# A change to a kernel

A Trainium2 kernel in raw Bass. Each change is traced through the code before it is run; then its result is given, and at the end why.

## The inputs

From the reference program:

~~~python
kernel_name = 'mk_hybrid_d2_jaxref_r8_120c12'
~~~

The reference program's inputs, by name, type and shape:

~~~text
L0_attn_a_x: float32 [16, 256, 128]
L0_attn_a_conv1_w: float32 [512, 1, 5]
L0_attn_a_conv1_b: float32 [512]
L0_attn_a_conv2_w: float32 [128, 4, 5]
L0_attn_a_conv2_b: float32 [128]
L0_attn_a_ln0_g: float32 [128]
L0_attn_a_ln0_b: float32 [128]
L0_attn_a_Wq: float32 [4, 128, 128]
L0_attn_a_bq: float32 [4, 128]
L0_attn_a_Wk: float32 [4, 128, 128]
L0_attn_a_bk: float32 [4, 128]
L0_attn_a_Wv: float32 [4, 128, 128]
L0_attn_a_bv: float32 [4, 128]
L0_attn_a_lnA_g: float32 [4, 128]
L0_attn_a_lnA_b: float32 [4, 128]
L0_attn_a_W1: float32 [128, 512]
L0_attn_a_b1: float32 [512]
L0_attn_a_W2: float32 [512, 128]
L0_attn_a_b2: float32 [128]
L0_attn_a_ln2_g: float32 [128]
L0_attn_a_ln2_b: float32 [128]
L0_attn_b_w_qkv: float32 [384, 128]
L0_attn_b_w_proj: float32 [128, 128]
L0_ffn_router_w: float32 [8, 128]
L0_ffn_router_b: float32 [8]
L0_ffn_expert_w: float32 [8, 128, 128]
L0_ffn_expert_b: float32 [8, 128]
L1_attn_a_Wqkv: float32 [128, 384]
L1_attn_a_bqkv: float32 [384]
L1_attn_a_Wo: float32 [128, 128]
L1_attn_a_bo: float32 [128]
L1_attn_b_Wqkv: float32 [384, 128]
L1_attn_b_bqkv: float32 [384]
L1_attn_b_Wo: float32 [128, 128]
L1_attn_b_bo: float32 [128]
L1_attn_b_wq: float32 [8]
L1_attn_b_wk: float32 [8]
L1_ffn_gamma: float32 [128]
L1_ffn_beta: float32 [128]
L1_ffn_Wr: float32 [128, 8]
L1_ffn_br: float32 [8]
L1_ffn_W1: float32 [8, 128, 512]
L1_ffn_b1: float32 [8, 512]
L1_ffn_W2: float32 [8, 512, 128]
L1_ffn_b2: float32 [8, 128]
~~~

## The kernel

This version passes the check below. Parts that the changes do not touch are left out, as marked.

~~~python
from collections import namedtuple
from contextlib import ExitStack
import numpy as np
import concourse.bass as bass
from concourse import mybir
F32 = mybir.dt.float32
BF16 = mybir.dt.bfloat16
U32 = mybir.dt.uint32
I32 = mybir.dt.int32
ALU = mybir.AluOpType
ACT = mybir.ActivationFunctionType
AX = mybir.AxisListType
P = 128
B = 16
N = 256
NT = N // P
C = 128
NH = 16
HD = C // NH
RW = 32
# ... lines 21 to 33 left out
SLOTS = 2 * P
MOST = HALF * P // SLOTS
TILES = 2 * MOST + E - 1
GY = 6
ROWS = TILES * SLOTS
FETCHED = 3
GR = 4
GROUPS = HALF // GR
def semaphores(nc, ctx, prefix, names):
    sems = {n: nc.alloc_semaphore(f"{prefix}_{n}") for n in names.split()}
# ... lines 44 to 59 left out
def spread(ap, n):
    return ap.unsqueeze(len(ap.shape)).broadcast_to([*ap.shape, n])
def column(t, l):
    return t[:, :].rearrange("p (l o) -> p l o", o=1)[:, l, :]
def conv_phase(nc, g):
# ... lines 65 to 73 left out
    QG = P // RW
    SETS = NG // QG
    RING = 3
    with ExitStack() as ctx:
# ... lines 78 to 87 left out
        w2 = sb("w2", [P, NG, 3, RW])
        wr = sb("wr", [P, NG, RW])
# ... lines 90 to 104 left out
        HT, ident, PS = g["HT"], g["ident"], g["PS"]
# ... lines 106 to 121 left out
        def _(sp):
# ... lines 123 to 147 left out
        def _(pool):
# ... lines 149 to 186 left out
        def _(v):
            def expand():
                v.wait_ge(s["w"], first)
                n = NG * NT * MULT
                v.tensor_tensor(w1[0:KR - 1, :, :].rearrange("p g (k c) -> p (g k) c", c=GC), spread(v1[0:KR - 1, :], GC),
                                m1[0:KR - 1, :].unsqueeze(1).broadcast_to([KR - 1, n, GC]), ALU.mult).then_inc(s["w1"], 1)
                n = NG * 3 * NT
                v.tensor_tensor(w2[:, :, :, :].rearrange("p g d (k c) -> p (g d k) c", c=GC), spread(v2[:, :], GC),
                                m2[:, :].unsqueeze(1).broadcast_to([P, n, GC]), ALU.mult).then_inc(s["w2"], 1)
# ... lines 196 to 260 left out
        def _(pe):
# ... lines 262 to 280 left out
            def conv2(i, k):
# ... lines 282 to 286 left out
                for q in range(QG):
                    pe.matmul(bank_y[RW * q:RW * (q + 1), k * n:(k + 1) * n], lhsT=wr[0:KR, QG * k + q, :],
                              rhs=windows(i, QG * k + q), start=True, stop=False, skip_group_check=True)
                for d in range(3):
                    for q in range(QG):
                        last = pe.matmul(bank_y[RW * q:RW * (q + 1), k * n:(k + 1) * n], lhsT=w2[:, QG * k + q, d, :],
# ... lines 293 to 325 left out
        def _(act):
# ... lines 327 to 358 left out
def linear_phase(nc, g):
    U = 4
    K = B * L
    with ExitStack() as ctx:
        s = semaphores(nc, ctx, "la", "zero pkv pq kv q k qs ks kcs ksum kmean km kvm kvbd kv2 kv2s den dens z qc qsn out yz y "
                                      "stats mv ve nm rstd shift un unt h blank late rows")
# ... lines 365 to 392 left out
        HT, ident, PS = g["HT"], g["ident"], g["PS"]
# ... lines 394 to 398 left out
        def rows(i, stored):
            return HT[:, i // (U * L) * U + i % U, :] if stored else h[:, i % U, :]
        def source(i):
            return rows(i, layer(i) == 0)
        def target(i):
            return rows(i, layer(i) == L - 1)
        @block.sync
        def _(sp):
# ... lines 407 to 411 left out
            for u in range(PARTS):
                rows = g["xs"][u].rearrange("(k p f) c -> k p (f c)", p=P, f=SLOTS // P)
                for k in range(TILES):
                    sp.dma_start(rows[k], blank[:, :]).then_inc(s["rows"], 16)
            for k in range(TILES):
                some = slice(k * SLOTS, (k + 1) * SLOTS)
                sp.dma_start(g["xs_back"][some, :], g["blank_rows"][some, :]).then_inc(s["rows"], 16)
            sp.wait_ge(s["late"], 16 * (len(g["late_loads"]) + 1))
            sp.wait_ge(s["rows"], 16 * (PARTS + 1) * TILES)
        @block.gpsimd
        def _(pool):
# ... lines 423 to 449 left out
        def _(v):
# ... lines 451 to 462 left out
            def take_kv(i):
                u = i % U
                bias = g["bkv"][:, layer(i), :].unsqueeze(1).broadcast_to([P, NT, 2 * C])
# ... lines 466 to 516 left out
        def _(pe):
# ... lines 518 to 555 left out
            def values(i):
# ... lines 557 to 560 left out
                for t in range(NT):
                    part, tok = A[u][:, t * C:(t + 1) * C], slice(t * P, (t + 1) * P)
# ... lines 563 to 587 left out
        def _(act):
# ... lines 589 to 645 left out
def ffn_phase(nc, g):
    U = 2
    steps = B // U
    with ExitStack() as ctx:
# ... lines 650 to 662 left out
        X, HT, ident, PS = g["X"], g["HT"], g["ident"], g["PS"]
# ... lines 664 to 668 left out
        gain = g["ln2_g"][:, :].unsqueeze(1).broadcast_to([P, U * NT, C])
        shift = g["ln2_b"][:, :].unsqueeze(1).broadcast_to([P, U * NT, C])
# ... lines 671 to 680 left out
        def _(pool):
# ... lines 682 to 698 left out
        def _(v):
# ... lines 700 to 727 left out
        def _(pe):
# ... lines 729 to 756 left out
        def _(act):
            act.preload_act_table_set("gelu_and_others")
            act.activation(g["identb"][:, :], ident[:, :], ACT.Copy)
            act.activation(g["trib"][:, :], g["tri"][:, 0, 0:P], ACT.Copy)
# ... lines 761 to 779 left out
def moe0_phase(nc, g, name):
# ... lines 781 to 786 left out
    with ExitStack() as ctx:
# ... lines 788 to 809 left out
        X, ident, PS = g["X"], g["ident"], g["PS"]
# ... lines 811 to 814 left out
        first = g["first"][:, :].unsqueeze(1).broadcast_to([P, U * NT, E])
# ... lines 816 to 823 left out
        def _(pool):
# ... lines 825 to 858 left out
        def _(v):
# ... lines 860 to 869 left out
            def prepare(i, par, add_last_bias=lambda: None, beside=lambda k: None):
# ... lines 871 to 886 left out
                bias = g["rb0"][:, :].unsqueeze(1).broadcast_to([P, NT, E])
# ... lines 888 to 954 left out
        def _(pe):
# ... lines 956 to 984 left out
                for u in range(U):
                    if b == 0:
                        finished(pe, s["acc"], ((i * NT + h) * EB - 1) * U + u)
                    else:
                        finished(pe, s["side"], ((i * NT + h - 1) * U + u + 1) * EB - 1)
                    pe.matmul(Y[u][:, b, :], lhsT=rT[:, par, u, h * P:(h + 1) * P],
                              rhs=g["ew0"][:, EB * b:EB * (b + 1), :], start=True, stop=True).then_inc(s["all"], 1)
            def prepare(i, par):
                turn_r(i, par)
                prepare_logits(i, par)
                products(i, par, 0, 0)
                turn_hot(i, par)
                products(i, par, 0, 1)
            def step(i, par, ahead):
                prepare_bias(i)
                if ahead:
                    turn_r(i + 1, 1 - par)
                products(i, par, 1, 0)
                if ahead:
                    prepare_logits(i + 1, 1 - par)
                products(i, par, 1, 1)
                if ahead:
                    products(i + 1, 1 - par, 0, 0)
                    turn_hot(i + 1, 1 - par)
                    products(i + 1, 1 - par, 0, 1)
            rounds(prepare, step)
        @block.scalar
        def _(act):
            def prepare_r(i):
                finished(act, s["rt"], i - 1)
                act.wait_ge(s["shift"], i + 1)
                for u in range(U):
                    for h in range(NT):
                        last = act.activation(r[:, u, h, :], xv[:, i, u, h, :], ACT.Identity, bias=shift[:, u, h:h + 1],
                                              scale=rstd[:, u, h:h + 1])
                last.then_inc(s["r"], 1)
            def prepare_rT(i, par):
                act.wait_ge(s["rt"], i + 1)
                for u in range(U):
                    last = act.activation(rT[:, par, u, :], T[u][:, 0:N], ACT.Copy)
                last.then_inc(s["rT"], 1)
            def prepare_exp(i):
                act.wait_ge(s["d"], i + 1)
                act.activation(dd[:, :, :, :], dd[:, :, :, :], ACT.Exp).then_inc(s["ex"], 1)
            def prepare_wsT(i):
                act.wait_ge(s["wst"], i + 1)
                finished(act, s["bias"], i - 1)
                for u in range(U):
                    last = act.activation(wsT[:, u, :], T[u][0:E, 0:N], ACT.Copy)
                last.then_inc(s["wsT"], 1)
            def prepare(i, par):
                prepare_r(i)
                prepare_rT(i, par)
                prepare_r(i + 1)
                prepare_exp(i)
                prepare_wsT(i)
            def weigh(i, par, h):
                for u in range(U):
                    act.wait_ge(s["all"], ((i * NT + h) * 2 + 1) * U + u + 1)
                    for e in range(EB):
                        act.activation(side[:, par, e, u, h, :], Y[u][:, 1, e * C:(e + 1) * C], ACT.Copy,
                                       scale=hot[:, par, u, h, EB + e:EB + e + 1]).then_inc(s["side"], 1)
            def step(i, par, ahead):
                act.wait_ge(s["ws"], i + 1)
                finished(act, s["added"], i - 2)
                weigh(i, par, 0)
                if ahead:
                    prepare_rT(i + 1, 1 - par)
                    prepare_exp(i + 1)
                weigh(i, par, 1)
                if ahead:
                    prepare_wsT(i + 1)
                if i + 2 < steps:
                    prepare_r(i + 2)
            rounds(prepare, step)
Routing = namedtuple("Routing", "s s1 s2 pos te tef clear consts stats aggr root residual scaled turn_rows take_rows "
                                "logits biased choose exps count ranks place scatter")
def attention_phase(nc, g, name, scale=1.0, norm_eps=None, weights=False, bias=False, causal=False, keep_max=False,
                    deflate=False, route=None, tail=False, table=False):
    G = 4
# ... lines 1065 to 1071 stand in the diff
    if keep_max:
        AHEAD0, AHEAD1, AHEAD2 = 4, 3, 2
        NSB, EXPS = 3, 1
        if causal:
            AT = {"rt": 0, "rT": 1, "minus1": 0, "turn1": 2, "take1": 4, "oT1": 3, "qkv": 4, "raw": 4,
                  "ot": 6, "y": 7, "minus0": 11, "turns": 8, "kT": 9, "qT": 9, "yt": 10, "yT": 10,
                  "oT0": 13, "proj": 12, "turn0": 13, "take0": 14, "x": 12, "stats": 5, "aggr": 9,
                  "rstd": 11, "r": 12, "newton": 0, "unit": 1, "wn": 2, "hi": 3, "lo": 3, "sq": 7,
                  "ss": 9, "affine": 10, "root": 13}
        else:
            AT = {"rt": 0, "rT": 0, "minus1": 0, "turn1": 2, "take1": 2, "oT1": 3, "qkv": 4, "raw": 5,
                  "ot": 6, "y": 6, "minus0": 11, "turns": 9, "kT": 8, "qT": 8, "yt": 10, "yT": 10,
                  "oT0": 13, "proj": 12, "turn0": 13, "take0": 13, "x": 13, "stats": 10, "aggr": 10,
                  "rstd": 9, "r": 9, "newton": 0, "unit": 1, "wn": 1, "hi": 2, "lo": 1, "sq": 5,
                  "ss": 7, "affine": 8, "root": 14}
    else:
        AHEAD0, AHEAD1, AHEAD2 = 3, 2, 1
        NSB, EXPS = 4, 2
        AT = {"vsq": 0, "stats": 2, "aggr": 3, "rstd": 5, "vv": 2, "r": 9, "oT1": 1, "ot": 5, "y": 4,
              "rt": 8, "rT": 8, "yv": 5, "qkv": 9, "raw": 5, "dot": 10, "yd": 10, "sq": 10,
              "turns": 13, "qT": 14, "kT": 14, "oT0": 12, "yt": 14, "yT": 14, "ss": 13, "affine": 12,
              "proj": 15, "x": 15, "root": 0, "newton": 3, "unit": 5, "hi": 5, "lo": 6}
    GROUP_AT = 3
    EARLY = 4 if keep_max else 0
    UNIT_AT = {2 * i + 3: i for i in range(GROUPS)}
    LAST_UNIT = 2 * GROUPS + 1
    CHOICE_AT = {(LAST_UNIT + 1, 3): 0, (LAST_UNIT + 1, 6): 1, (LAST_UNIT + 1, 9): 2, (LAST_UNIT + 1, 12): 3}
    TAIL_AT = {((0, 1, 2, 4, 6, 8)[i // 3], 3 + 5 * (i % 3)): i for i in range(HALF)}
    n_prob = NT * N - (P if causal else 0)
    SEG = 3 if causal else NT
    seg_len = P if causal else N
    with ExitStack() as ctx:
        s = semaphores(nc, ctx, name, "zero consts stats mv vareps rstd r rt rT qkv0 qkv1 raw0 raw sq ss sse ln root nwa "
                                      "nwb nwc rn unit wn hi lo kt qt kT qT top mx seg nhi0 nhi1 nlo0 nlo1 turn0 turn1 qh0 "
                                      "qh1 sc exp tri pv oT0 oT1 ot den y vsq vv vmax vinv yv dot dotv vd yd yt yT proj xb x"
                                      + " tg0 tg1 tg2 tg3 tg4 tg5 tcm1 tcm" * tail
                                      + " rb0 rb1 cps cs tps vconst vtab" * table)
        def sb(nm, shape, dt=F32):
            return ctx.enter_context(nc.sbuf_tensor(name + nm, shape, dt))
        half = sb("half", [P, NT])
        eps = sb("eps", [P, NT])
        st = sb("st", [P, NT, 6])
        mv = sb("mv", [P, NT, 2])
        ve = sb("ve", [P, NT])
        rstd = sb("rstd", [P, NT])
        r = sb("r", [P, NT, C])
        rT = sb("rT", [P, N])
        wqk = sb("wqk", [P, C])
        qk = sb("qk", [P, NT, 2 * C])
        sq = sb("sq", [P, NT, 2 * C])
        ss = sb("ss", [P, NT, 2 * NH])
        rn = sb("rn", [P, NT, 2 * NH])
        ln = sb("ln", [P, NT, 2 * NH])
        nw = sb("nw", [P, NT, 2 * NH])
        qT = sb("qT", [P, 2, G, N], BF16)
        qM = sb("qM", [P, G, N], BF16)
        kT = sb("kT", [P, 4, G, N], BF16)
        mx = sb("mx", [P, NH, SEG])
        prob = sb("prob", [P, RING, NT * N])
        oT = sb("oT", [P, G, N])
        den = sb("den", [P, NT, NH])
        y = sb("y", [P, NT, C])
        vs = sb("vs", [P, NT, C])
        t = sb("t", [P, NT, C])
        dot = sb("dot", [P, NT, NH])
        vv = sb("vv", [P, NT, NH])
        yT = sb("yT", [P, N])
        X, ident, PS = g["X"], g["ident"], g["PS"]
        parts, va, identb, trib = g["parts"], g["va"], g["identb"], g["trib"]
        wqkv, wo = g[name + "_wqkv"], g[name + "_wo"]
        SB = [PS[:, i, :] for i in range(NSB)]
        if keep_max:
            MB = PS[:, 3:5, :]
            MB0 = [PS[:, 0:2, :] if j % 2 and j < PAIRS - 1 else MB for j in range(PAIRS)]
            OB, M0, M1 = PS[:, 5, :], PS[:, 6, :], PS[:, 7, :]
            bank_qkv, bank_k, bank_q = (M1, M0), M1, M0
        else:
            OB, M0, M1, M2 = PS[:, 4, :], PS[:, 5, :], PS[:, 6, :], PS[:, 7, :]
            bank_qkv, bank_k, bank_q = (M2, M2), M2, M1
        if table:
# ... lines 1152 to 1158 left out
        def lane(h):
            return RW * (h % S)
# ... lines 1161 to 1163 left out
        if table:
            @block.sync
            def _(sp):
                sp.dma_start(g["wtab"][:, :, 0:FF + FJ], g["wtab_in"]).then_inc(s["vtab"], 16)
                sp.wait_ge(s["vconst"], 1)
                sp.dma_start(g["wtab"][:, :, FF + FJ:WROW], vconst[:, :].unsqueeze(1).broadcast_to([E, P, C]))\
                  .then_inc(s["vtab"], 16)
                sp.wait_ge(s["vtab"], 32)
        if route:
            @block.sync
            def _(sp):
# ... lines 1175 to 1180 left out
                rows = g["xs"][0].rearrange("(i h p) c -> p i h c", h=SLOTS // P, p=P)
                for i in range(FETCHED):
                    sp.dma_start(g["gx"][:, i], rows[:, i]).then_inc(route.s[f"gx{i}"], 16)
        @block.gpsimd
        def _(pool):
# ... lines 1186 to 1196 left out
            def prepare_r(b):
# ... lines 1198 to 1203 left out
                if bias:
                    pool.wait_ge(s["r"], b + 1)
                    pool.tensor_tensor(X[:, b], X[:, b], g[name + "_bo"][:, :].unsqueeze(1).broadcast_to([P, NT, C]),
# ... lines 1207 to 1227 left out
            def prepare_wn(b):
                pool.wait_ge(s["consts"], 1)
                pool.wait_ge(s["unit"], b + 1)
                pool.tensor_tensor(qk[:, :, C:2 * C], qk[:, :, C:2 * C], wqk[:, :].unsqueeze(1).broadcast_to([P, NT, C]),
# ... lines 1232 to 1238 left out
            def select(b, j):
                pool.wait_ge(s["exp"], b * NH + 2 * j + 2)
                for h in (2 * j, 2 * j + 1):
                    part = prob[:, h % RING, :].rearrange("p (t n) -> p t n", n=N)[:, :, 0:P]
                    last = pool.affine_select(out=part, in_=part, compare_op=ALU.is_ge, fill=0.0, base=0,
# ... lines 1244 to 1268 left out
            def step(b):
                for h in range(NH):
                    if causal and h % 2:
# ... lines 1272 to 1292 left out
                    if b + AHEAD0 < B:
                        if h == AT["rstd"]:
                            prepare_rstd(b + AHEAD0)
                        if h == AT["r"] and keep_max:
# ... lines 1297 to 1305 left out
            if keep_max:
# ... lines 1307 to 1309 left out
            for b in range(AHEAD1):
                if b + 1 < AHEAD0 and not keep_max:
                    prepare_rstd(b + 1)
                if b == 2 and keep_max:
# ... lines 1314 to 1318 left out
                if b == 1 and keep_max:
# ... lines 1320 to 1339 left out
        def _(v):
# ... lines 1341 to 1384 left out
            def prepare_hi(b):
                v.wait_ge(s["wn" if weights else "unit" if normed else "raw"], b + 1)
                finished(v, s["kt"], b - 2)
                finished(v, s["turn1" if keep_max else "qt"], b - 2)
                for w in range(2):
                    rows = parts[:, b % 2, :, w, :, 0:KEYED].rearrange("p t n (k d) -> p t n k d", d=HD)
                    for t in range(NT):
                        src = qk[:, t, w * C:(w + 1) * C].rearrange("p (n d) -> p n d", d=HD)
                        last = v.tensor_copy(rows[:, t, :, 0:2 + w:1 + w], src.unsqueeze(2).broadcast_to([P, NH, 2, HD]))
                last.then_inc(s["hi"], 1)
            def take_q(b):
                if keep_max:
# ... lines 1397 to 1401 left out
            def prepare_max(b, j):
                v.wait_ge(s["top"], b * PAIRS + j + 1)
                bank = MB if b else MB0[j]
                v.tensor_reduce(mx[:, 2 * j:2 * j + 2, :],
                                bank[:, :, 0:SEG * seg_len].rearrange("p h (s n) -> p h s n", n=seg_len), AX.X,
                                ALU.max).then_inc(s["mx"], 1)
            def prepare_minus(b, half):
                part = slice(half * HN, (half + 1) * HN)
                finished(v, s[("turn0", "turn1")[half]], b - 2)
                v.wait_ge(s["mx"], b * PAIRS + (half + 1) * PAIRS // 2)
                if causal:
# ... lines 1413 to 1415 left out
                hi, lo = (parts[:, b % 2, :, 0, part, KEYED + k] for k in range(2))
# ... lines 1417 to 1420 left out
            def complete_y(b):
                finished(v, s["yt"], b - 1)
                v.wait_ge(s["ot"], b + 1)
                cols = [(M0, M1)[h][:, :].rearrange("p (n r) -> p n r", r=RW) for h in range(NT)]
# ... lines 1425 to 1446 left out
            def complete_x(b):
# ... lines 1448 to 1450 left out
                v.tensor_tensor(X[:, b], X[:, b], M1[:, 0:N].rearrange("p (t c) -> p t c", t=NT),
                                ALU.add).then_inc(s["x"], 1)
            def step(b):
                for h in range(NH):
                    if keep_max and h % 2 == 0 and b + 1 < B:
                        prepare_max(b + 1, h // 2)
                    if keep_max and h == AT["minus1"]:
                        prepare_minus(b, 1)
                    if keep_max and h == AT["minus0"] and b + 1 < B:
# ... lines 1460 to 1479 left out
                    if b + AHEAD0 < B:
# ... lines 1481 to 1484 left out
                        if h == AT["r"] and not keep_max:
# ... lines 1486 to 1498 left out
            def route_step(b, h):
# ... lines 1500 to 1505 left out
                if b - 1 in UNIT_AT and h == 2:
                    route.biased(v, UNIT_AT[b - 1], M1)
                if (b, h) in CHOICE_AT:
                    route.choose(v, 0, CHOICE_AT[b, h])
                if b == LAST_UNIT + 1:
                    if h == 13:
                        route.count(v, 0)
                    if h == 15:
                        route.place(v, 0, 0, M1)
                if b == LAST_UNIT + 2 and h == 8:
                    route.place(v, 0, 1, M1)
# ... lines 1517 to 1529 left out
            for b in range(2):
                prepare_stats(b)
                prepare_aggr(b)
                if not keep_max:
# ... lines 1534 to 1536 left out
            for b in range(2):
                prepare_raw(b)
                if keep_max and b == 1:
# ... lines 1540 to 1542 left out
                if b < AHEAD2 and not (keep_max and b):
                    prepare_hi(b)
                if b + 2 < AHEAD0 and not (keep_max and b):
                    prepare_stats(b + 2)
                    prepare_aggr(b + 2)
                if b == 1 and not keep_max:
                    prepare_r(2)
                if b == 0 and not keep_max:
                    take_q(0)
                    if table:
                        constant_rows()
            if keep_max:
                for j in range(PAIRS):
                    prepare_max(0, j)
                    if j == PAIRS // 2 - 1:
                        prepare_minus(0, 0)
                    if j == PAIRS - 3:
                        prepare_hi(1)
                        prepare_stats(3)
                        prepare_aggr(3)
                    if j == PAIRS - 2:
                        prepare_raw(2)
                take_q(1)
                if normed:
                    prepare_ss(2)
            steps(step)
            complete_y(B - 1)
            if deflate:
                complete_vv(B - 1)
                complete_dot(B - 1)
            complete_x(B - 1)
        @block.tensor
        def _(pe):
            def turned(dst, b, what, groups):
                for i, gg in enumerate(groups):
                    for h in range(NT):
                        last = turn(nc, dst.bitcast(BF16)[:, i * N + h * P:i * N + (h + 1) * P],
                                    parts[:, b % 2, h, what, S * gg:S * gg + S, :], identb[:, :])
                return last
            def prepare_rt(b):
                pe.wait_ge(s["r"], b + 1)
                for h in range(NT):
                    last = turn(nc, M0[:, h * P:(h + 1) * P], r[:, h, :], ident[:, :])
                last.then_inc(s["rt"], 1)
            def prepare_qkv(b, h):
                pe.wait_ge(s["rT"], b + 1)
                pe.matmul(bank_qkv[h][:, 0:3 * C], lhsT=rT[:, h * P:(h + 1) * P], rhs=wqkv[:, :],
                          start=True, stop=True).then_inc(s["qkv1" if h else "qkv0"], 1)
            def turn_k(b):
                pe.wait_ge(s["lo"], b + 1)
                turned(bank_k, b, 1, range(G)).then_inc(s["kt"], 1)
            def turn_q(b):
                pe.wait_ge(s["lo"], b + 1)
                turned(bank_q, b, 0, range(G)).then_inc(s["qt"], 1)
            def turn_minus(b, half):
                pe.wait_ge(s[("nlo0", "nlo1")[half]], b + 1)
                turned(M0, b, 0, range(half * G // 2, (half + 1) * G // 2)).then_inc(s[("turn0", "turn1")[half]], 1)
            def prepare_top(b, j):
                if j == 0:
                    pe.wait_ge(s["kT"], b + 1)
                    pe.wait_ge(s["qT"], b + 1)
                finished(pe, s["mx"], b * PAIRS + j - 1 if b or j == PAIRS - 1 else j - 2)
                bank = MB if b else MB0[j]
                for t in range(NT):
                    keys = (t + 1) * P if causal else N
                    for i in range(2):
                        h = 2 * j + i
                        rows = slice(lane(h), lane(h) + KEYED)
                        last = pe.matmul(bank[:, i, t * seg_len:t * seg_len + keys],
                                         lhsT=qT[rows, b % 2, h // S, t * P:(t + 1) * P],
                                         rhs=kT[rows, b % 4, h // S, 0:keys], start=(t == 0 or not causal),
                                         stop=not causal, skip_group_check=causal)
                if causal:
                    for i in range(2):
                        for at in (0, 2):
                            last = pe.matmul(bank[:, i, at * P:(at + 1) * P], lhsT=identb[:, :], rhs=trib[:, :],
                                             start=False, stop=True, skip_group_check=True)
                last.then_inc(s["top"], 1)
            def scores(b, j):
                if j == 0:
                    pe.wait_ge(s["kT"], b + 1)
                    pe.wait_ge(s["qh0" if keep_max else "qT"], b + 1)
                if j == PAIRS // 2 and keep_max:
                    pe.wait_ge(s["qh1"], b + 1)
                finished(pe, s["exp"], b * NH + 2 * j + 1 - NSB)
                for t in range(NT):
# ... lines 1629 to 1640 stand in the diff
                        pe.wait_ge(s["vconst"], 1)
                    finished(pe, s["oT1"], b - 1)
                    pe.wait_ge(s["raw"], b + 1)
                if gg == G // 2:
                    pe.wait_ge(s["oT0"], b + 1)
                if causal:
                    pe.wait_ge(s["tri"], b * PAIRS + 2 * gg + 2)
                else:
                    pe.wait_ge(s["exp"], b * NH + S * gg + S)
                for t in range(NT):
                    lo = t * P if causal else 0
                    at = N if t else 0
                    for j in range(S):
                        h = S * gg + j
                        last = pe.matmul(OB[RW * j:RW * (j + 1), gg % 2 * N + lo:gg % 2 * N + N], lhsT=va[:, b % 4, t, h, :],
                                         rhs=prob[:, h % RING, at:at + N - lo], start=(t == 0), stop=(t == NT - 1),
                                         skip_group_check=causal)
                last.then_inc(s["pv"], S)
            def complete_ot(b):
                pe.wait_ge(s["oT1"], b + 1)
                for h in range(NT):
                    for gg in range(G):
                        last = turn(nc, (M0, M1)[h][:, gg * P:(gg + 1) * P], oT[:, gg, h * P:(h + 1) * P], ident[:, :])
                last.then_inc(s["ot"], 1)
            def complete_yt(b):
                pe.wait_ge(s["yd" if deflate else "y"], b + 1)
                for h in range(NT):
                    last = turn(nc, M0[:, h * P:(h + 1) * P], y[:, h, :], ident[:, :])
                last.then_inc(s["yt"], 1)
            def complete_proj(b):
                pe.wait_ge(s["yT"], b + 1)
                for h in range(NT):
                    last = pe.matmul(M1[:, h * C:(h + 1) * C], lhsT=yT[:, h * P:(h + 1) * P], rhs=wo[:, :],
                                     start=True, stop=True)
                last.then_inc(s["proj"], 1)
            def group(b, h):
                if h % S == GROUP_AT:
                    if h > S:
                        products(b, h // S - 1)
                    elif b:
                        products(b - 1, G - 1)
            def step_with_max(b):
                for h in range(NH):
# ... lines 1684 to 1689 stand in the diff
                    if h == AT["rt"] and b + AHEAD1 < B:
                        prepare_rt(b + AHEAD1)
                    if h == AT["turn1"]:
                        if b + AHEAD1 < B:
                            pe.wait_ge(s["rT"], b + AHEAD1 + 1)
                        turn_minus(b, 1)
                    if h == AT["qkv"] and b + AHEAD1 < B:
                        if route and b - 1 in UNIT_AT:
                            pe.wait_ge(route.s["lgb"], UNIT_AT[b - 1] + 1)
                        if route and b == LAST_UNIT + 2:
                            pe.wait_ge(route.s["rb"], 1)
                        if b >= 2:
                            pe.wait_ge(s["x"], b - 1)
                        else:
                            pe.wait_ge(s["kT"], b + 2)
                        prepare_qkv(b + AHEAD1, 0)
                        pe.wait_ge(s["qh1"], b + 1)
                        prepare_qkv(b + AHEAD1, 1)
                    if h == AT["ot"] and b:
                        if b + AHEAD1 < B:
                            pe.wait_ge(s["raw"], b + AHEAD1 + 1)
                        else:
                            pe.wait_ge(s["qh1"], b + 1)
                            pe.wait_ge(s["x"], b - 1)
                        complete_ot(b - 1)
                    if h == AT["turns"] and b + AHEAD2 < B:
                        if b:
                            pe.wait_ge(s["y"], b)
                        else:
                            pe.wait_ge(s["raw"], AHEAD1 + 1)
                        turn_k(b + AHEAD2)
                        turn_q(b + AHEAD2)
                    if h == AT["yt"] and b:
                        if b + AHEAD2 < B:
                            pe.wait_ge(s["qT"], b + AHEAD2 + 1)
                        complete_yt(b - 1)
                    if h == AT["proj"] and b:
                        if b + AHEAD2 < B:
                            pe.wait_ge(s["kT"], b + AHEAD2 + 1)
                        complete_proj(b - 1)
                    if h == AT["turn0"] and b + 1 < B:
                        if b:
                            pe.wait_ge(s["yT"], b)
                        else:
                            pe.wait_ge(s["qT"], AHEAD2 + 1)
                        turn_minus(b + 1, 0)
                    if route and h == 14 and b in UNIT_AT:
                        pe.wait_ge(s["x"], b)
                        route.turn_rows(pe, UNIT_AT[b], M1)
                    if route and h == 1 and b - 1 in UNIT_AT:
                        route.logits(pe, UNIT_AT[b - 1], M1)
                    if route and h == 14 and b == LAST_UNIT + 1:
                        pe.wait_ge(s["x"], b)
                        route.ranks(pe, 0, M1)
            def step_plain(b):
                for h in range(NH):
                    if h % 2:
                        scores(b, h // 2)
                    group(b, h)
                    if h == AT["ot"] and b:
                        if b > 1:
                            pe.wait_ge(s["yT"], b - 1)
                            pe.wait_ge(s["x"], b - 1)
                        else:
                            pe.wait_ge(s["qT"], 2)
                        complete_ot(b - 1)
                    if h == AT["rt"] and b + AHEAD1 < B:
                        finished(pe, s["y"], b - 1)
                        prepare_rt(b + AHEAD1)
                    if h == AT["qkv"] and b + AHEAD1 < B:
                        if b:
                            pe.wait_ge(s["kT"], b + 1)
                        else:
                            pe.wait_ge(s["raw"], 2)
                        prepare_qkv(b + AHEAD1, 0)
                        pe.wait_ge(s["raw0"], b + AHEAD1 + 1)
                        prepare_qkv(b + AHEAD1, 1)
                    if h == AT["turns"] and b + AHEAD2 < B:
                        if b:
                            pe.wait_ge(s["y"], b)
# ... lines 1770 to 1796 left out
            if keep_max:
# ... lines 1798 to 1824 left out
                pe.wait_ge(s["yT"], B - 1)
            else:
# ... lines 1827 to 1842 left out
                pe.wait_ge(s["yT"], B - 1)
# ... lines 1844 to 1849 left out
        def _(act):
            act.preload_act_table_set("natural_log_exp_and_others")
            def prepare_rT(b):
                act.wait_ge(s["rt"], b + 1)
                finished(act, s["qkv1"], b - 1)
                act.activation(rT[:, :], M0[:, 0:N], ACT.Copy).then_inc(s["rT"], 1)
# ... lines 1856 to 1865 left out
            def take_minus(b, half):
                act.wait_ge(s[("turn0", "turn1")[half]], b + 1)
                act.activation(qM[:, half * G // 2:(half + 1) * G // 2, :].rearrange("p g n -> p (g n)"),
                               M0.bitcast(BF16)[:, 0:G // 2 * N], ACT.Copy).then_inc(s[("qh0", "qh1")[half]], 1)
# ... lines 1870 to 1884 left out
            def complete_yT(b):
                act.wait_ge(s["yt"], b + 1)
                finished(act, s["proj"], b - 1)
                act.activation(yT[:, :], M0[:, 0:N], ACT.Copy).then_inc(s["yT"], 1)
            def step(b):
                for h in range(NH):
                    if h % EXPS == EXPS - 1 and (b or h >= EARLY):
                        exps(b, h + 1 - EXPS)
                    if h == AT["root"] and normed:
                        if keep_max and b + AHEAD1 < B:
                            prepare_root(b + AHEAD1)
                        if not keep_max and b + AHEAD2 < B:
# ... lines 1897 to 1899 left out
                    if keep_max and h == AT["take1"]:
# ... lines 1901 to 1905 left out
                    if h == AT["yT"] and b:
# ... lines 1907 to 1909 left out
                    if keep_max and h == AT["take0"] and b + 1 < B:
                        take_minus(b + 1, 0)
                    if route and b in UNIT_AT:
                        if h in (11, 13):
                            route.scaled(act, UNIT_AT[b], (h - 11) // 2)
                        if h == 15:
                            route.take_rows(act, UNIT_AT[b], M1)
                    if route and b == LAST_UNIT + 1 and h == 5:
# ... lines 1918 to 1920 left out
            if keep_max:
# ... lines 1922 to 1943 left out
def routing(nc, ctx, g, name, back=False):
# ... lines 1945 to 1991 left out
    first = g["first"][:, :].unsqueeze(1).broadcast_to([P, HALF, E])
    bias = g["rb1"][:, :].unsqueeze(1).broadcast_to([P, GR, E])
    ZEROED = 11
    def part(i):
        u, gi = divmod(i, GROUPS)
        return u, slice(gi * GR, (gi + 1) * GR)
# ... lines 1998 to 2048 left out
    def scaled(act, i, side):
        u, _ = part(i)
# ... lines 2051 to 2057 left out
    def residual(v, i):
        u, _ = part(i)
# ... lines 2060 to 2065 left out
    def turn_rows(pe, i, bank):
        pe.wait_ge(s["n"], 2 * i + 2)
        finished(pe, s["nT"], i - 1)
        for t in range(GR):
            last = turn(nc, bank[:, t * P:(t + 1) * P], n[:, i // GROUPS, i % GROUPS * GR + t, 0:C], ident[:, :])
        last.then_inc(s["nt"], 1)
    def take_rows(act, i, bank):
        act.wait_ge(s["nt"], i + 1)
        finished(act, s["lgm"], i - 2)
        act.activation(nT[:, i % 2, :], bank, ACT.Identity, bias=g["beta"][:, 0:1],
                       scale=g["gamma"][:, 0:1]).then_inc(s["nT"], 1)
    def logits(pe, i, bank):
        pe.wait_ge(s["nT"], i + 1)
        finished(pe, s["lgb"], i - 1)
        for t in range(GR):
            last = pe.matmul(bank[:, t * E:(t + 1) * E], lhsT=nT[:, i % 2, t * P:(t + 1) * P], rhs=g["rw1"][:, :],
                             start=True, stop=True)
        last.then_inc(s["lgm"], 1)
    def biased(v, i, bank):
# ... lines 2085 to 2087 left out
        v.tensor_tensor(lg[:, ts, :], bank[:, 0:GR * E].rearrange("p (t e) -> p t e", e=E), bias, ALU.add)\
# ... lines 2089 to 2132 left out
            v.tensor_tensor(ab[:, 8:, :], h1[:, :, :], h2[:, :, :], ALU.add).then_inc(s["both"], 1)
# ... lines 2134 to 2158 left out
    def place(v, u, part, M):
        rank = M[:, 0:HALF * E].rearrange("p (t e) -> p t e", e=E)
        total = M[:, HALF * E:HALF * E + E]
        many = g["many"][:, :].unsqueeze(1).broadcast_to([P, E, MOST])
        number = g["number"][:, :].unsqueeze(2).broadcast_to([P, TILES, E])
        if part == 0:
# ... lines 2165 to 2178 left out
            v.tensor_tensor(ge[:, :, :], number, nb[:, 8:].unsqueeze(1).broadcast_to([P, TILES, E]),
                            ALU.is_ge).then_inc(s["ge"], 1)
            v.wait_ge(s["base"], u + 1)
            v.tensor_tensor(t1[:, :, :], rank, base[:, :].unsqueeze(1).broadcast_to([P, HALF, E]),
# ... lines 2183 to 2210 left out
def sparse_phase(nc, g, name, route, out=None):
# ... lines 2212 to 2227 left out
    with ExitStack() as ctx:
# ... lines 2229 to 2248 left out
        X, ident, PS = g["X"], g["ident"], g["PS"]
# ... lines 2250 to 2253 left out
        xt_rows = [rows.rearrange("(i h p) c -> p i h c", h=T2, p=P) for rows in xs]
        yt_rows = [rows.rearrange("(i h p) c -> p i h c", h=T2, p=P) for rows in ys]
# ... lines 2256 to 2277 left out
        def _(sp):
# ... lines 2279 to 2340 left out
        def _(pool):
# ... lines 2342 to 2376 left out
        def _(v):
# ... lines 2378 to 2384 left out
            def take_out(q):
# ... lines 2386 to 2388 left out
                v.tensor_tensor(yo[:, q % RING], DN[:, 0:T2 * C].rearrange("p (h c) -> p h c", h=T2),
                                weights_of(q)[:, FF + FJ:WROW].unsqueeze(1).broadcast_to([P, T2, C]), ALU.add).then_inc(s["y"], 1)
# ... lines 2391 to 2463 left out
        def _(pe):
# ... lines 2465 to 2514 left out
        def _(act):
# ... lines 2516 to 2547 left out
def build(nc, d, out):
    with ExitStack() as ctx:
# ... lines 2550 to 2554 left out
        g["PS"] = ctx.enter_context(nc.psum_tensor("PS", [P, 8, 512], F32))
        g["parts"] = sb("parts", [P, 2, NT, 2, NH, RW], BF16)
        g["va"] = sb("va", [P, 4, NT, NH, RW])
        g["identb"] = sb("identb", [P, P], BF16)
        g["trib"] = sb("trib", [P, P], BF16)
# ... lines 2560 to 2564 left out
        g["xs"] = [nc.dram_tensor(f"rows_in{u}", (ROWS, C), F32, kind="Internal").ap() for u in range(PARTS)]
        g["xs_back"] = nc.dram_tensor("rows_marked", (ROWS, C + 2), F32, kind="Internal").ap()
        g["blank_rows"] = d["blank_rows"]
        g["z"] = nc.dram_tensor("rows_back", (2 * HALF * P + ROWS, C), F32, kind="Internal").ap()
        g["ys"] = [nc.dram_tensor(f"rows_out{u}", (ROWS, C), F32, kind="Internal").ap() for u in range(PARTS)]
        def const(name, shape, when="loads"):
            g[name] = sb("k_" + name, shape)
            full = g[name][tuple(slice(None) for _ in shape)]
# ... lines 2573 to 2591 left out
        with ExitStack() as kept:
            route = routing(nc, kept, g, "m1a")
            attention_phase(nc, g, "a1", scale=HD ** -0.5, bias=True, causal=True, keep_max=True, route=route)
            sparse_phase(nc, g, "m1a", route)
        with ExitStack() as kept:
            route = routing(nc, kept, g, "m1b", back=True)
            attention_phase(nc, g, "a2", norm_eps=1e-6, weights=True, bias=True, keep_max=True, route=route, tail=True)
# ... lines 2599 to 2613 left out
def tables():
# ... lines 2615 to 2623 left out
    freqs = np.repeat(np.arange(N, dtype=np.float32)[:, None] * inv[None, :].astype(np.float32), 2, axis=-1)
# ... lines 2625 to 2634 left out
    t["blank_rows"] = np.zeros((ROWS, C + 2), np.float32)
    t["blank_rows"][:, C] = HALF * P + np.arange(ROWS)
# ... lines 2637 to 2640 left out
def conv_weights(w1, b1, w2, b2):
# ... lines 2642 to 2661 left out
    res[sh * gc] = np.repeat(b2.reshape(ng, 1, gc), NT, axis=1)
    bias = np.repeat(b1.reshape(ng, 1, gc, MULT).transpose(0, 1, 3, 2), NT, axis=1)
# ... lines 2664 to 2715 left out
~~~

## The check

Each version is built for the chip and then run in the instruction-level simulator with its race detector on. The run must end, and the outputs must be finite and agree with the reference within bounds. A version can fail by a data race, a semaphore race, a deadlock, NaN or inf, wrong values, a read of memory that it has not written, or a refusal by the build. The simulator fills memory that was never written with NaN and refuses most reads of bytes that still belong to an earlier tile.

## Change 1, to the kernel above

~~~diff
--- before.py
+++ after.py
@@ -1065,7 +1065,6 @@
     S = NH // G
     RING = 8
     KEYED = 3 * HD
-    ROWS = KEYED + (2 if keep_max else 0)
     HN = NH // 2
     PAIRS = NH // 2
     normed = norm_eps is not None
@@ -1629,12 +1628,23 @@
                     lo = t * P if causal else 0
                     at = N if t else 0
                     for h in (2 * j, 2 * j + 1):
-                        rows = slice(lane(h), lane(h) + ROWS)
+                        rows = slice(lane(h), lane(h) + RW)
                         src = qM[rows, h // S, lo:N] if keep_max else qT[rows, b % 2, h // S, lo:N]
                         last = pe.matmul(SB[(b * NH + h) % NSB][:, at:at + N - lo],
                                          lhsT=kT[rows, b % 4, h // S, t * P:(t + 1) * P], rhs=src, start=True, stop=True)
                         if t == NT - 1:
                             last.then_inc(s["sc"], 1)
+            def repeat(bank):
+                for _ in range(3):
+                    pe.matmul(bank[:, 0:N], lhsT=identb[:, :], rhs=trib[:, :].unsqueeze(1).broadcast_to([P, NT, P]),
+                              start=True, stop=True)
+            def fill(b, h):
+                if h in (0, 2) and (b % 2 and b <= LAST_UNIT or b > LAST_UNIT + 2) or h == 4 and b > LAST_UNIT + 2:
+                    pe.wait_ge(s["x"], b - 1)
+                    repeat(M1)
+                if h == 12:
+                    pe.wait_ge(s["yT"], b)
+                    repeat(M0)
             def products(b, gg):
                 if gg == 0:
                     if table and b == 0:
@@ -1684,6 +1694,8 @@
                     if h % 2 == 0:
                         if b or h >= EARLY:
                             scores(b, h // 2)
+                        if b >= (LAST_UNIT + 3 if causal else 2):
+                            fill(b, h)
                         if b + 1 < B:
                             prepare_top(b + 1, h // 2)
                     group(b, h)
~~~

### Trace

1. The diff, hunk by hunk.
- Hunk 1 removes the local `ROWS = KEYED + (2 if keep_max else 0)` of `attention_phase`.
- Hunk 2a: `scores` takes `rows` of `kT`, `qM` and `qT` over `RW` partitions instead of `ROWS`.
- Hunk 2b adds `repeat(bank)`, three matmuls of `identb` with a broadcast `trib` into `bank[:, 0:N]`, and `fill(b, h)`, which writes M1 (bank 7) after a wait on `x` and M0 (bank 6) after a wait on `yT`.
- Hunk 3 calls `fill` in `step_with_max` at even h, from b = `LAST_UNIT + 3` (a1, causal) or b = 2 (a2).

2. Constants. HD = 8, S = 4, KEYED = 24, so the old ROWS was 26 with keep_max and 24 without. `HALF` is in lines left out. `TAIL_AT` indexes six entries by `i // 3`, so HALF ≤ 18, and `ab[:, 8:, :]` fits no other bound directly. HALF = 16 is taken as the working value: GROUPS = 4, UNIT_AT = {3:0, 5:1, 7:2, 9:3}, LAST_UNIT = 9. The name `ROWS` now falls to the module constant; no printed line of `attention_phase` still uses it.

3. The wider rows. `lane(h)` is 0, 32, 64 or 96, and 32 rows from each fill one row group exactly. Are rows 26..31 written? `turned` transposes `parts[:, b % 2, h, what, S*gg:S*gg+S, :]`, all 32 columns per head, into 128 PSUM partitions. `take_minus` copies `M0.bitcast(BF16)[:, ...]` into `qM` on all partitions. So columns 26..31 of `parts` are read already by the transposes, and those rows of `qM` are written. Their value comes from whatever initialises `parts`, as do the kT and qT copies; those lines are left out. The phases allocate a `zero` semaphore. The key side must hold a constant at columns 24, 25 to carry `hi, lo`, so some initialising write to `parts` exists. Whether it zeroes 26..31 is not printed. In the plain phase rows 24, 25 join too; the order of that phase relative to a1 and a2 is also left out. This stays open.

4. Operands of `repeat`. The output is 256 fp32 columns inside one bank; both inputs are bf16 in SBUF. The moving pattern is [128, 2, 128] with step 0 in the middle dimension, a step along the partition. The Trainium skill does not say whether TensorE takes a zero step. `identb` and `trib` are written in `ffn_phase` and read by `prepare_top`. With `start=True, stop=True` the bits of banks 6 and 7 are cleared; every printed matmul into M0 or M1 starts its own group, so no sum is broken.

5. TensorE neighbours. The Trainium skill (PSUM) states that matmuls start and complete in program order. `repeat` uses all 128 rows; its neighbours write SB banks (`scores`) and MB (`prepare_top`), not banks 6 or 7. Later readers of M0 and M1 wait on a semaphore of a later matmul, which finishes after `repeat`. The question is therefore only whether earlier readers have finished.

6. M0 at h = 12, `pe.wait_ge(s["yT"], b)`. The last writer is `complete_yt(b - 1)` at h = 10, and its reader `complete_yT(b - 1)` raises `yT` to b. Earlier M0 readers: `qT` is awaited before `complete_yt`, `y` at `turns`, `raw` at `ot`, `qh1` at `qkv`. For b = 15, `turns` is skipped, but `complete_yt(14)` waits on `y ≥ 15`. For b < 15 the next writer is `turn_minus(b + 1, 0)` at h = 13. Can the earlier wait hang? `complete_proj(b - 1)` waits for the same `yT ≥ b` later in the same h = 12. Only `prepare_top(b + 1, 6)` lies between, since `group` acts at h % 4 = 3. It feeds `mx` on VectorE; ScalarE reaches `yT` at its h = 10 after exps of heads up to 10, whose scores were issued at PE h = 10. The wait is met.

7. M1 in a1, b = 12..15, h = 0, 2, 4. `x ≥ b - 1` closes the read in `complete_x(b - 2)` of the projection issued at step b - 1, h = 12. VectorE does that at its step b - 1, h = 12, with nothing from PE step b needed. `kT` of `turn_k` was awaited before that projection when it ran (`b + AHEAD2 < B`). Last route use of M1: `route.ranks` at b = 10, h = 14, and `place(0)` at VectorE step 10; `place(1)` at step 11, h = 8, is passed M1 too. Hm-free check at b = 12, h = 0: `x ≥ 11` is `complete_x(10)`, at VectorE step 11, h = 12, after `place(1)`. At b = 11, `qkv` already waits `rb ≥ 1` before overwriting M1. Between h = 0 and h = 4 no other M1 writer exists once b > 11, and at h = 4 `fill` precedes `prepare_qkv` in code. a1 closes.

8. M1 in a2, b = 2..11. The condition admits h = 0, 2 for b = 3, 5, 7, 9 only.
- b = 3: last M1 write is `complete_proj(1)` at step 2, read closed by `x ≥ 2`. No `turn_rows` at step 2, as 2 is not in UNIT_AT.
- b = 5: step 3 h = 14 `turn_rows(0)`, ScalarE `take_rows`, step 4 h = 1 `logits(0)` after `nT ≥ 1`, VectorE `biased`, awaited by `lgb ≥ 1` at step 4 `qkv`. Then qkv, ot, `turn_k`, and proj of step 4, each guarded; `x ≥ 4` closes the last.
- b = 9: same pattern with unit 2 finished at step 8.
- Even b (4..10), where M1 holds live `turn_rows` or `logits` data at h = 0, 2, are excluded, and so is b = 11, where ranks are live.
- b = 12..15: as step 7, with `x` at h = 13.
The exclusion is written in `LAST_UNIT` and parity, so it holds for another HALF too.

9. The a2 tail. `TAIL_AT` keys fall at b in 0, 1, 2, 4, 6, 8; its code is left out. No printed TensorE line of `step_with_max` uses it, so no printed M0 or M1 access belongs to it.

10. Wait on `x` moved earlier in a2. The old `x ≥ b - 1` sat at h = 4; now h = 0. VectorE's `complete_x(b - 2)` at step b - 1, h = 13 follows `prepare_max(b, 6)`, fed at PE step b - 1, h = 12, and needs proj from that same h. ScalarE and Pool steps before it depend on earlier PE work. All waits are `wait_ge` on single counters, and `repeat` increments nothing.

11. Weighing. No printed line gives a race, hang or broken group. The riskiest new access is `repeat(M1)` beside the routing data, closed by `pe.wait_ge(s["x"], b - 1)` with the parity and `LAST_UNIT` condition. Open points rest on unprinted matter: contents of `parts` columns 26..31 and acceptance of the zero-step moving operand. The forecast is a pass.

Verdict before the run: it passes the check (chance of passing: 77 in 100).

### Result

The version passed the check. It also gave the right result on a Trainium2 chip.

## Why change 1 passed

A near version failed with a data race:

~~~text
PsumBankConflict: PSUM bank conflict (core 0): Activation READ(PS) and the earlier PE WRITE(PS) both use PSUM bank 6, partitions 0-31, and nothing orders them: the earlier instruction is PE instruction #5507 and engine Activation is only synchronized with PE instructions through #5497.
Prior Instruction I-18461 :  PE Matmult out=[dt.float32@PS_set+3328:[[4096, 128], [1, 256]]] in=[dt.bfloat16@trib_set:[[128, 128], [0, 2], [1, 128]], dt.bfloat16@identb_set:[[128, 128], [1, 128]]] start_tensor_calc=True stop_tensor_calc=True tile_size=(128, 128) tile_position=(0, 0) 
[cut]
~~~

From that version to this one:

~~~diff
--- before.py
+++ after.py
@@ -1066,6 +1066,4 @@
     RING = 8
     KEYED = 3 * HD
-    FILLED = range(B - 6 if causal else 1, B)
-    FILL_AT = (0, 2, 12, 14)
     HN = NH // 2
     PAIRS = NH // 2
@@ -1637,8 +1635,15 @@
                         if t == NT - 1:
                             last.then_inc(s["sc"], 1)
-            def fill():
-                for _ in range(2):
-                    pe.matmul(M0[:, N:2 * N], lhsT=identb[:, :], rhs=trib[:, :].unsqueeze(1).broadcast_to([P, NT, P]),
+            def repeat(bank):
+                for _ in range(3):
+                    pe.matmul(bank[:, 0:N], lhsT=identb[:, :], rhs=trib[:, :].unsqueeze(1).broadcast_to([P, NT, P]),
                               start=True, stop=True)
+            def fill(b, h):
+                if h in (0, 2) and (b % 2 and b <= LAST_UNIT or b > LAST_UNIT + 2) or h == 4 and b > LAST_UNIT + 2:
+                    pe.wait_ge(s["x"], b - 1)
+                    repeat(M1)
+                if h == 12:
+                    pe.wait_ge(s["yT"], b)
+                    repeat(M0)
             def products(b, gg):
                 if gg == 0:
@@ -1690,6 +1695,6 @@
                         if b or h >= EARLY:
                             scores(b, h // 2)
-                        if b in FILLED and h in FILL_AT:
-                            fill()
+                        if b >= (LAST_UNIT + 3 if causal else 2):
+                            fill(b, h)
                         if b + 1 < B:
                             prepare_top(b + 1, h // 2)
~~~

The added matmuls produce nothing that is read, but each is a TensorE write into a PSUM bank that ScalarE and VectorE read. The Trainium skill, "PSUM — Partial Sum Buffer", gives the rule: two engines in one bank × quadrant at once collide, even on disjoint columns. The message applies the same rule.

The near version relied on columns. `fill()` wrote `M0[:, N:2 * N]` at `FILL_AT = (0, 2, 12, 14)` with no wait. The message's `PS_set+3328` is 6 × 512 + 256, and its inputs are `trib` and `identb`, so I-18461 is that write. The printed ScalarE reads of M0 cover only the first 256 fp32 columns and wait on the transposes that feed them and, for `prepare_rT` and `complete_yT`, on an earlier matmul (`qkv1`, `proj`), never on a later fill. The message does not name the read. It is likely `prepare_rT` (`rt` at h = 0, fill at h = 2) or `take_minus` (`turn0` at h = 13, fill at h = 14). The fill at h = 12 also came before any printed wait on `yT`, so no printed line ordered it against `complete_yT` either.

This version writes M0 only at h = 12, behind `pe.wait_ge(s["yT"], b)`, which `complete_yT(b - 1)` raises when its read finishes. For b < 15 the next printed reader, `take_minus`, waits on `turn0`, a later TensorE instruction; at b = 15 it is `complete_y`, which waits on `ot`. The fills at h = 0, 2, 4 go to M1 behind `pe.wait_ge(s["x"], b - 1)`, and the test on `b % 2` and `LAST_UNIT` skips the steps where routing data is live there.

The trace in hindsight. Step 6 decided it, closing M0 with the `yT` wait; steps 7 and 8 closed M1. Step 11 ranked `repeat(M1)` riskiest, while the near version failed on bank 6, M0. Step 10 is false in part: "The old `x ≥ b - 1` sat at h = 4" holds up to b = 12; for b = 13..15 `qkv` is skipped and the wait sat at `ot`, h = 6. Step 6 names only b = 15 for the skipped `turns`; `b + AHEAD2 < B` skips it at b = 14 too, and the wait on `y` in `complete_yt` covers both. Step 5 is false at b = 15, h = 12: `prepare_top` is skipped there, so the next TensorE write after `repeat(M0)` is `complete_proj` into bank 7, which is still not the bank being filled. Step 2 guessed HALF = 16. Steps 3 and 9, and the place of `complete_x` in steps 7 and 10, rested on left-out lines. The right result on the chip settles, for these inputs, the zero-step `trib` operand and the wider rows.

To carry over. When filler matmuls are added to a PSUM bank that ScalarE or VectorE also reads, check by bank, not by column, that each one waits for the bank's last read and that the next read is ordered behind it, for instance by a wait on it or on a later TensorE matmul or transpose.
